# A change to a kernel

A Trainium2 kernel in raw Bass. Each change is traced through the code before it is run; then its result is given, and at the end why.

## The inputs

From the reference program:

~~~python
kernel_name = 'mk_decoder_postln_d1_seqx_r4_f02ba1'
~~~

The reference program's inputs, by name, type and shape:

~~~text
x: float32 [16, 256, 256]
ctx_1024: float32 [16, 256, 256]
itok_BxSx2_0_63: int32 [16, 256, 2]
L0_attn_qkv_weight: float32 [768, 256]
L0_attn_proj_weight: float32 [256, 256]
L0_attn_proj_bias: float32 [256]
L0_xattn_Wq: float32 [256, 256]
L0_xattn_Wk: float32 [256, 256]
L0_xattn_Wv: float32 [256, 256]
L0_xattn_Wo: float32 [256, 256]
L0_xattn_bo: float32 [256]
L0_ffn_U1: float32 [256, 64]
L0_ffn_V1: float32 [64, 1024]
L0_ffn_b1: float32 [1024]
L0_ffn_U2: float32 [1024, 64]
L0_ffn_V2: float32 [64, 256]
L0_ffn_b2: float32 [256]
~~~

## The kernel

This version passes the check below. Parts that the changes do not touch are left out, as marked.

~~~python
from contextlib import ExitStack
import numpy as np
import concourse.bass as bass
from concourse import mybir
F32 = mybir.dt.float32
F32R = mybir.dt.float32r
F16 = mybir.dt.float16
I32 = mybir.dt.int32
U32 = mybir.dt.uint32
ALU = mybir.AluOpType
ACT = mybir.ActivationFunctionType
AX = mybir.AxisListType
P = 128
B, T, C = 16, 256, 256
TT = T // P
CC = C // P
H1, D1 = 32, 8
G1 = P // D1
H2, D2 = 16, 16
PR = 2 * D2
TR = P // 2
SR = PR + D2
NB = 3
HEADS = [8 * c + 2 * e + 4 * s + f for c in range(CC) for e in range(2) for s in range(2) for f in range(2)]
NQ = 8
HC = 4
HP = 32
VW = P + G1
R, F = 64, 1024
FB = 512
NFB = B * T // FB
NF = F // P
SCALE = float(D2) ** -0.5
LN_EPS = 1e-5
DEN_EPS = 1e-15
MAX_UNIT = 256.0
MAX_CLAMP = 1.6e7
MAGIC = 1.5 * 2.0 ** 23
TWO_PI = 2 * np.pi
PI_A = 6.28125
PI_B = float(np.float32(np.float32((TWO_PI - PI_A) * 2 ** 20).round() / 2 ** 20))
PI_C = float(np.float32(TWO_PI - PI_A - PI_B))
HALF_PI = float(np.float32(np.pi / 2))
PI_LOW = 3.1415925
def wait(eng, sem, value):
    if not isinstance(value, int) or value > 0:
        eng.wait_ge(sem, value)
def build(nc, a):
    ctx = ExitStack()
    with ctx:
        def sb(name, shape, dt=F32):
            return ctx.enter_context(nc.sbuf_tensor(name, shape, dt))
        def pb(name, shape, dt=F32):
            return ctx.enter_context(nc.psum_tensor(name, shape, dt))
        def sem(name):
            return ctx.enter_context(nc.semaphore(name))
        def parts(name, shape):
            return sb(name + "_h", shape, F32R), sb(name + "_l", shape, F32R)
# ... lines 59 to 80 left out
        probs = sb("probs", [P, 4, HC, T])
# ... lines 82 to 120 left out
        k_blk = [sb(f"k_blk{i}", [P, HC, 2, T], F16) for i in range(NB)]
# ... lines 122 to 149 left out
        SC = [pb(f"SC{i}", [P, HC, T]) for i in range(2)]
        FR = [pb(f"FR{i}", [P, 512]) for i in range(2)]
        BK = [pb(f"BK{i}", [P, 512]) for i in range(2)]
# ... lines 153 to 182 left out
        s_s1_mm, s_shift_mm, s_s2_mm, s_pv_mm = map(sem, ("s_s1_mm", "s_shift_mm", "s_s2_mm", "s_pv_mm"))
# ... lines 184 to 186 left out
        s_q1_ev, s_kv1_ev, s_k2_ev, s_v2_ev, s_vk_ev, s_lin_ev = map(
            sem, ("s_q1_ev", "s_kv1_ev", "s_k2_ev", "s_v2_ev", "s_vk_ev", "s_lin_ev"))
        s_lint_ev, s_proj_ev, s_x1t_ev, s_q2_ev = map(sem, ("s_lint_ev", "s_proj_ev", "s_x1t_ev", "s_q2_ev"))
        s_max, s_shift_ev, s_exp = map(sem, ("s_max", "s_shift_ev", "s_exp"))
        s_pvc_ev, s_pvd_ev = sem("s_pvc_ev"), sem("s_pvd_ev")
        s_att_ev, s_attt_ev, s_wo_ev, s_x2t_ev, s_p_ev = map(
            sem, ("s_att_ev", "s_attt_ev", "s_wo_ev", "s_x2t_ev", "s_p_ev"))
# ... lines 194 to 207 left out
        def wait_apart(eng, sem, value):
            wait(eng, sem, value)
            eng.sem_inc(s_apart, 1)
        N_W_REST, N_BIAS = 5, 3
        N_K_DMA, N_Q_DMA = 8, 2
        def on(i):
            return 0 <= i < B
        LAST = B - 1
        def flat(ap):
            return ap.rearrange("p a b -> p (a b)")
# ... lines 218 to 223 left out
        N_STAGED = [16, 16, 16, 16, 16, 16, 16, 16, 32, 32]
        KV1, KV1_C1, Q1, K2, V2, P1, Q2, O2, V1, DD2 = range(10)
        N_DVE_LO = 6
        SA, SB = SC
# ... lines 228 to 232 left out
            def load_x_fm(m):
                wait(sp, s_xs, m - 1)
                sp.dma_start(x_fm[:, m % 2], a["x_fm"][m]).then_inc(s_x_fm[m % 2], 16)
            def load_x_tm(m):
                wait(sp, s_proj_ev, m - 1)
                sp.dma_start(x_tm[:, m % 2], a["x_tm"][m]).then_inc(s_x_tm[m % 2], 16)
            def load_c(m):
                wait(sp, s_cs, m - 1)
                sp.dma_start(c_fm[:, m % 2], a["c_fm"][m]).then_inc(s_c_fm[m % 2], 16)
            def place_k(n):
                sp.wait_ge(s_k_rope, n + 1)
                wait(sp, s_s2_mm, NQ * (n - 2))
                for e in range(2):
                    for s in range(2):
                        for f in range(2):
                            src, dst = PR * (e + 2 * s) + D2 * f, TR * s + D2 * f
                            sp.dma_start(
                                k_blk[n % NB][dst:dst + D2].rearrange("p (c e) f t -> p c e f t", e=2)[:, :, e, f],
                                k_rope[src:src + D2]).then_inc(s_k_placed[n % NB], 16)
            def place_q(n):
                sp.wait_ge(s_q_rope, n + 1)
                grp = q_grp[n % NB][:].rearrange("p (c e) t -> p e c t", e=2)
                for s in range(2):
                    src, dst = TR * s + PR, TR * s
                    sp.dma_start(grp[dst:dst + PR, 1], grp[src:src + PR, 0]).then_inc(s_q_placed[n % NB], 16)
            def stage_in(k, dst, name):
                sp.dma_start(dst, a[name]).then_inc(s_stage[k], 16)
# ... lines 260 to 292 left out
            def tables_in(lo, hi, done):
                for i, dst in enumerate((cos_t, sin_t)):
                    sp.dma_start(dst[:, lo:hi], a["rope"][i].rearrange("c h f n -> (c h f) n")[:, lo:hi].unsqueeze(0)
                                 .broadcast_to([8, D2, hi - lo])).then_inc(done, 16)
            def tables_of_pair(k):
                tables_in((2 * k + 2) * T, (2 * k + 4) * T, s_tab_in[k % 2])
            tables_in(0, 2 * T, s_tab_first)
            def keep(q):
                sp.wait_ge(s_x2b, q + 1)
                sp.dma_start(a["x2"][q], x2b[:, q % 2]).then_inc(s_x2_out[q % 2], 16)
# ... lines 303 to 333 left out
            def fetch(i, h):
                sp.dma_start(x2_blk[:, h], a["x2"][bass.ds(2 * i + h, 1)].rearrange("o p t c -> (o p) t c")
                             ).then_inc(s_x2_in[h], 16)
            def ffn_block(i, more=True):
                for h in range(2):
                    if more:
                        sp.wait_ge(s_y3, 2 * i + h + 3)
                        fetch(i + 1, h)
                for h in range(2):
                    sp.wait_ge(s_y, 4 * i + 2 * h + 2)
                    sp.dma_start(a["out"][bass.ds(2 * i + h, 1)].rearrange("o p t c -> (o p) t c"),
                                 y_out[:, h]).then_inc(s_out[h], 16)
# ... lines 346 to 359 left out
        def _(pool):
            def split_in(m, src, dst, loaded, used, s_hi, s_lo):
                pool.wait_ge(loaded[m % 2], 16 * (m // 2 + 1))
                for done, count in used:
                    wait(pool, done, count)
                hi, lo, x = flat(dst[0][:]), flat(dst[1][:]), flat(src[:, m % 2])
                pool.tensor_scalar(hi, x, 1.0, 0.0, ALU.mult, ALU.add).then_inc(s_hi, 1)
                pool.wait_ge(s_hi, m + 1)
                pool.tensor_tensor(lo, x, hi.bitcast(F32), ALU.subtract).then_inc(s_lo, 1)
            def split_x(m):
                split_in(m, x_fm, xs_fm, s_x_fm, ((s_kv1_mm, 2 * m), (s_q1_mm, m)), s_x_hi, s_xs)
            def split_c(m):
                split_in(m, c_fm, cs_fm, s_c_fm, ((s_v2_mm, m), (s_k2_mm, m)), s_c_hi, s_cs)
            def residual_bias(m):
                pool.wait_ge(s_x_tm[m % 2], 16 * (m // 2 + 1))
                if m == 0:
                    pool.wait_ge(s_bias, 16 * N_BIAS)
                pool.tensor_tensor(x_tm[:, m % 2], x_tm[:, m % 2], b_p1[:].unsqueeze(1).broadcast_to([P, TT, C]),
                                   ALU.add).then_inc(s_xb, 1)
            def rope_k(n):
                cos, sin = (t[:, n * T:(n + 1) * T].unsqueeze(1).broadcast_to([P, CC, T]) for t in (cos_t, sin_t))
                if n == 1:
                    pool.wait_ge(s_tab_first, 32)
                if n >= 2 and n % 2 == 0:
                    pool.wait_ge(s_tab_in[(n // 2 - 1) % 2], 32 * ((n // 2 - 1) // 2 + 1))
                pool.wait_ge(s_k2_ev, n + 1)
                pool.tensor_tensor(k_cos[:], k16[:], cos, ALU.mult).then_inc(s_k_part, 1)
                pool.wait_ge(s_k_rot, n + 1)
                pool.tensor_tensor(k_sin[:], k_rot[:], sin, ALU.mult).then_inc(s_k_part, 1)
                if n >= 1:
                    pool.wait_ge(s_k_placed[(n - 1) % NB], 16 * N_K_DMA * ((n - 1) // NB + 1))
                pool.wait_ge(s_k_part, 2 * n + 2)
                pool.tensor_tensor(k_rope[:], k_cos[:], k_sin[:], ALU.add).then_inc(s_k_rope, 1)
            def att_lo(p):
                pool.wait_ge(s_att_hi, p + 1)
                pool.wait_ge(s_att_raw, p + 1)
                pool.tensor_tensor(flat(att_fm[1][:]), flat(att_raw[:]), flat(att_fm[0][:]).bitcast(F32), ALU.subtract
                                   ).then_inc(s_attt_ev, 1)
            def rstd1(n):
                if n == 0:
                    pool.wait_ge(s_half, 1)
                pool.wait_ge(s_ve1, 2 * n + 2)
                pool.tensor_tensor(rs1[:], ve1[:], minus_half[:], ALU.pow).then_inc(s_rs1, 1)
                pool.wait_ge(s_rs1, n + 1)
                pool.tensor_tensor(mr1[:], nm1[:], rs1[:], ALU.mult).then_inc(s_mr1, 1)
            def residual2(n):
                pool.wait_ge(s_x1, 2 * n + 2)
                wait(pool, s_wo_ev, n - 2)
                pool.tensor_tensor(x1b[:, n % NB], x1_tm[:], b_o2[:].unsqueeze(1).broadcast_to([P, TT, C]),
                                   ALU.add).then_inc(s_x1b, 1)
            def norm2(q):
                pool.wait_ge(s_ve2, 2 * q + 2)
                pool.tensor_tensor(rs2[:], ve2[:], minus_half[:], ALU.pow).then_inc(s_rs2, 1)
                pool.wait_ge(s_rs2, q + 1)
                wait(pool, s_x2t_mm, q)
                for t in range(TT):
                    pool.tensor_scalar(x2_tm[:, t], y2[:, t], nm2[:, t:t + 1], rs2[:, t:t + 1],
                                       ALU.add, ALU.mult).then_inc(s_x2, 1)
            def keep_x2(q):
                pool.wait_ge(s_x2, 2 * q + 2)
                wait(pool, s_x2_out[q % 2], 16 * (q // 2))
                pool.tensor_tensor(x2b[:, q % 2], x2_tm[:],
                                   b_ff2[:].unsqueeze(1).broadcast_to([P, TT, C]), ALU.add).then_inc(s_x2b, 1)
            def step(b):
                n, m, p, q = b + 2, b + 3, b - 1, b - 2
                if on(q):
                    norm2(q)
                if on(n):
                    rstd1(n)
                if on(m + 1):
                    split_x(m + 1)
                if on(p):
                    att_lo(p)
                if on(n):
                    rope_k(n)
                if on(q):
                    keep_x2(q)
                if on(n):
                    residual2(n)
                if on(m):
                    residual_bias(m)
                if on(m):
                    split_c(m)
            pool.memset(minus_half[:], -0.5).then_inc(s_half, 1)
            pool.memset(kv1_tm[:], 1.0).then_inc(s_ones, 1)
            for i in range(NB):
                pool.memset(k_blk[i][:].bitcast(F32), 0.0).then_inc(s_k_zeros, 1)
            split_x(0)
            split_c(0)
# ... lines 449 to 452 left out
            def weights_lo(k, done):
                pool.wait_ge(s_w_hi, k + 1)
                src, hi, lo = split[k]
                pool.tensor_tensor(lo, src, hi.bitcast(F32), ALU.subtract).then_inc(done, 1)
            residual_bias(0)
            split_x(1)
            split_c(1)
            weights_lo(Q2, s_qo_lo)
            rstd1(0)
            split_x(2)
            residual2(0)
            rope_k(1)
            residual_bias(1)
            split_c(2)
            weights_lo(O2, s_qo_lo)
            rstd1(1)
            weights_lo(V1, s_ff_lo)
            split_x(3)
            residual2(1)
            weights_lo(DD2, s_ff_lo)
            residual_bias(2)
            for b in range(B):
                step(b)
            norm2(LAST - 1)
            keep_x2(LAST - 1)
            att_lo(LAST)
            norm2(LAST)
            keep_x2(LAST)
            def norm3(i):
                for h in range(2):
                    pool.wait_ge(s_ve3, 4 * i + 2 * h + 2)
                    pool.tensor_tensor(rs3[:, h], ve3[:, h], minus_half[:], ALU.pow).then_inc(s_rs3, 1)
                    wait_apart(pool, s_rs3, 2 * i + h + 1)
                    if not isinstance(i, int) or i > 0:
                        wait_apart(pool, s_out[h], 16 * i)
                    for t in range(TT):
                        pool.tensor_scalar(y_out[:, h, t], y3[:, h, t], nm3[:, h, t:t + 1], rs3[:, h, t:t + 1],
                                           ALU.add, ALU.mult).then_inc(s_y, 1)
            norm3(0)
            with pool.Fori(1, NFB) as i:
                norm3(i)
        @block.scalar
        def _(act):
# ... lines 496 to 502 left out
            def weights_hi(k):
                act.wait_ge(s_stage[k], N_STAGED[k])
                src, hi, _ = split[k]
                act.activation(hi, src, ACT.Copy).then_inc(s_w_hi, 1)
# ... lines 507 to 510 left out
            act.activation(tab[:, 1], red[:, 0], ACT.Sin).then_inc(s_tab, 1)
            act.activation(tab[:, 2], red[:, 0], ACT.Sin, scale=-1.0).then_inc(s_tab, 1)
            act.wait_ge(s_ones, 1)
            def ev_q1(m):
                act.wait_ge(s_q1_mm, m + 1)
                act.activation(q1_fm[:].rearrange("p c t -> p (c t)"), BK[0][:], ACT.Relu).then_inc(s_q1_ev, 1)
            def ev_kv1(m, t, src):
                act.wait_ge(s_kv1_mm, 2 * m + t + 1)
                act.activation(kv1_tm[:, t, :, 0:P], src[:].rearrange("p (c e) -> p c e", e=P),
                               ACT.Relu).then_inc(s_kv1_ev, 1)
            def ev_v2(n, src=BK[0]):
                if n == 0:
                    act.wait_ge(s_v_ones, NB)
                act.wait_ge(s_v2_mm, n + 1)
                act.activation(v_aug[n % NB][:, :, :, 0:D2],
                               src[:].rearrange("p (t h d) -> p t h d", t=TT, h=H2),
                               ACT.Copy).then_inc(s_v2_ev, 1)
            def ev_k2(n, src=FR[0]):
                act.wait_ge(s_k2_mm, n + 1)
                wait(act, s_k_rope, n)
                act.activation(flat(k16[:]), src[:], ACT.Copy).then_inc(s_k2_ev, 1)
            def ev_q2(n, src=FR[0]):
                act.wait_ge(s_q2_mm, n + 1)
                wait(act, s_q_rope, n)
                act.activation(flat(q16[:]), src[:], ACT.Copy).then_inc(s_q2_ev, 1)
            def ev_pv(b, half):
                act.wait_ge(s_pv_mm, NQ * b + NQ // 2 * (half + 1))
                act.activation(o_fm[:, 2 * half:2 * half + 2].rearrange("p q t -> p (q t)"), BK[half][:], ACT.Copy
                               ).then_inc((s_pvc_ev, s_pvd_ev)[half], 1)
            def ev_shift(b):
                act.wait_ge(s_shift_mm, b + 1)
                act.activation(q_grp[b % NB][TR + PR:P], shift_t16[TR + PR:P].unsqueeze(1).broadcast_to([PR, HC, T]),
                               ACT.Copy).then_inc(s_shift_ev, 1)
            def ev_lint(m, src=FR[0]):
                act.wait_ge(s_lint_mm, m + 1)
                act.activation(flat(lin_fm[0][:]), src[:], ACT.Copy).then_inc(s_lin_hi, 1)
            def norm1(n):
                act.wait_ge(s_mr1, n + 1)
                wait(act, s_x1b, n)
                for t in range(TT):
                    act.activation(x1_tm[:, t], y1[:, t], ACT.Identity, bias=mr1[:, t:t + 1],
                                   scale=rs1[:, t:t + 1]).then_inc(s_x1, 1)
            def ev_att(p):
                act.wait_ge(s_att_mm, p + 1)
                act.activation(flat(att_fm[0][:]), BK[1][:], ACT.Copy).then_inc(s_att_hi, 1)
                act.activation(flat(att_raw[:]), BK[1][:], ACT.Copy).then_inc(s_att_raw, 1)
            def ev_x1(n, src=FR[0]):
                act.wait_ge(s_x1t_mm, n + 1)
                act.activation(flat(x1_fm[0][:]), src[:], ACT.Copy).then_inc(s_x1_hi, 1)
            def ev_x2t(q):
                act.wait_ge(s_x2t_mm, q + 1)
                act.activation(x2_fm[:].rearrange("p c t -> p (c t)"), FR[1][:], ACT.Copy).then_inc(s_x2t_ev, 1)
            def ev_p(q):
                act.wait_ge(s_p_mm, q + 1)
                wait(act, s_p_ev, q)
                act.activation(p_hi[R:P], FR[1][R:P, 0:T], ACT.Copy).then_inc(s_p_hi, 1)
                act.activation(p_fm[0:R, q * T:(q + 1) * T], FR[1][0:R, 0:T], ACT.Copy).then_inc(s_p_hi, 1)
            def exp_chunk(b, j):
                if b == 0 and j == 0:
                    act.wait_ge(s_tab_out, 16 * 8)
                    act.wait_ge(s_w_lo, N_DVE_LO)
                    act.wait_ge(s_qo_lo, 2)
                    act.wait_ge(s_ff_lo, 2)
                act.wait_ge(s_s2_mm, NQ * b + j + 1)
                wait(act, s_pv_mm, NQ * b + j - 3)
                act.activation(probs[:, j % 4], SB[:], ACT.Exp, scale=SCALE).then_inc(s_exp, 1)
            def step(b):
                n, m, p, q = b + 2, b + 3, b - 1, b - 2
                if on(p):
                    exp_chunk(p, 7)
                if on(b):
                    ev_shift(b)
                if on(m):
                    ev_kv1(m, 0, FR[1])
                    ev_q1(m)
                if on(b):
                    exp_chunk(b, 0)
                if on(p):
                    ev_pv(p, 1)
                if on(m):
                    ev_kv1(m, 1, FR[0])
                if on(b):
                    exp_chunk(b, 1)
                if on(n):
                    norm1(n)
                if on(n):
                    ev_k2(n)
                if on(b):
                    exp_chunk(b, 2)
                if on(n):
                    ev_x1(n)
                if on(p):
                    ev_att(p)
                if on(b):
                    exp_chunk(b, 3)
                if on(q):
                    ev_x2t(q)
                if on(n):
                    ev_q2(n)
                if on(q):
                    ev_p(q)
                if on(b):
                    exp_chunk(b, 4)
                    ev_pv(b, 0)
                if on(b):
                    exp_chunk(b, 5)
                if on(n):
                    ev_v2(n)
                if on(m):
                    ev_lint(m)
                if on(b):
                    exp_chunk(b, 6)
# ... lines 623 to 635 left out
            norm1(0)
            ev_k2(1, SA0)
            ev_x1(0, SB0)
            weights_hi(DD2)
            ev_v2(1)
            ev_q2(0, SB1)
            ev_lint(1)
            act.preload_act_table(ACT.Exp)
            ev_kv1(2, 0, BK[1])
            ev_kv1(2, 1, FR[1])
            ev_q1(2)
            norm1(1)
            ev_x1(1, FR[1])
            ev_q2(1)
            ev_lint(2, FR[1])
            for b in range(B):
                step(b)
            exp_chunk(LAST, 7)
            ev_pv(LAST, 1)
            act.sem_inc(s_gelu, 4)
            def gelu(i, f):
                wait(act, s_u2_mm, NF * i + f + 1)
                act.wait_ge(s_h_mm, NF * i + f + 1)
                act.activation(gel[:, f % 4], SC[f % 4 // 2][:].rearrange("p h t -> p (h t)")[
                    :, FB * (f % 2):FB * (f % 2) + FB], ACT.Gelu_apprx_tanh,
                    bias=b_ff1[:, f:f + 1]).then_inc(s_gelu, 1)
            def ev_qf(i):
                act.wait_ge(s_u2_mm, NF * i + NF + 4)
                act.activation(qf_fm[0][:], FR[0][:], ACT.Copy).then_inc(s_qf_hi, 1)
            gelu(0, 0)
            gelu(0, 1)
            ev_att(LAST)
            gelu(0, 2)
# ... lines 669 to 682 left out
        def _(dve):
# ... lines 684 to 700 left out
            def weights_lo(k):
                dve.wait_ge(s_w_hi, k + 1)
                src, hi, lo = split[k]
                dve.tensor_tensor(lo, src, hi.bitcast(F32), ALU.subtract).then_inc(s_w_lo, 1)
# ... lines 705 to 709 left out
            dve.wait_ge(s_red, 1)
            dve.tensor_scalar(red[:, 1], red[:, 1], PI_LOW, -PI_LOW, ALU.min, ALU.max).then_inc(s_ang, 1)
            for k in (Q1, K2, V2):
                weights_lo(k)
# ... lines 714 to 716 left out
            def vk(n, src=FR[1]):
                dve.wait_ge(s_vk_mm, n + 1)
                dve.tensor_tensor(vk_sb[:], src[:, 0:CC * VW].rearrange("p (c e) -> p c e", c=CC),
                                  vk_mask[:].unsqueeze(1).broadcast_to([P, CC, VW]), ALU.mult).then_inc(s_vk_ev, 1)
# ... lines 721 to 735 left out
            def turn_halves(dst, src, s_rot):
                dve.stream_shuffle(dst[:].bitcast(U32), src[:].bitcast(U32), [i ^ (D2 // 4) for i in range(32)]
                                   ).then_inc(s_rot, 1)
            def k_halves(n):
                dve.wait_ge(s_k2_ev, n + 1)
                turn_halves(k_rot, k16, s_k_rot)
            def rope_k_first():
                cos, sin = (t[:, 0:T].unsqueeze(1).broadcast_to([P, CC, T]) for t in (cos_t, sin_t))
                dve.wait_ge(s_tab_first, 32)
                dve.tensor_tensor(k_cos[:], k16[:], cos, ALU.mult).then_inc(s_k_part, 1)
                dve.wait_ge(s_k_rot, 1)
                dve.tensor_tensor(k_sin[:], k_rot[:], sin, ALU.mult).then_inc(s_k_part, 1)
                dve.wait_ge(s_k_part, 2)
                dve.tensor_tensor(k_rope[:], k_cos[:], k_sin[:], ALU.add).then_inc(s_k_rope, 1)
            def rope_q(n):
                dve.wait_ge(s_q2_ev, n + 1)
                turn_halves(rot, q16, s_q_rot)
                if n == 0:
                    dve.wait_ge(s_q_zeros, NB)
                if n >= 2 and n % 2 == 0:
                    dve.wait_ge(s_tab_in[(n // 2 - 1) % 2], 32 * ((n // 2 - 1) // 2 + 1))
                cos, sin = (t[:, n * T:(n + 1) * T].unsqueeze(1).broadcast_to([P, CC, T]) for t in (cos_t, sin_t))
                dve.tensor_tensor(q_cos[:], q16[:], cos, ALU.mult).then_inc(s_q_part, 1)
                dve.wait_ge(s_q_rot, n + 1)
                dve.tensor_tensor(q_sin[:], rot[:], sin, ALU.mult).then_inc(s_q_part, 1)
            def rope_q_sum(n):
                wait(dve, s_s2_mm, NQ * (n - 2))
                dve.wait_ge(s_q_part, 2 * n + 2)
                dve.tensor_tensor(q_grp[n % NB][:].rearrange("p (c e) t -> p e c t", e=2)[:, 0], q_cos[:], q_sin[:],
                                  ALU.add).then_inc(s_q_rope, 1)
            def lint(n, src=FR[0]):
                dve.wait_ge(s_lin_hi, n + 1)
                dve.tensor_tensor(flat(lin_fm[1][:]), src[:], flat(lin_fm[0][:]).bitcast(F32), ALU.subtract
                                  ).then_inc(s_lint_ev, 1)
            def add1(n, src=FR[1]):
                dve.wait_ge(s_proj_mm, n + 1)
                dve.wait_ge(s_xb, n + 1)
                wait(dve, s_x1, 2 * n)
                dve.tensor_tensor(y1[:], src[:].rearrange("p (t c) -> p t c", t=TT), x_tm[:, n % 2], ALU.add
                                  ).then_inc(s_proj_ev, 1)
            def stats(y, ready, st, s_st, mv, s_mv, base):
                dve.wait_ge(*ready)
                for t in range(TT):
                    dve.bn_stats(st[:, t], y[:, t]).then_inc(s_st, 1)
                for t in range(TT):
                    wait_apart(dve, s_st, base + t + 1)
                    dve.bn_aggr(mv[:, t], st[:, t]).then_inc(s_mv, 1)
                dve.wait_ge(s_mv, base + TT)
            def stats1(n):
                stats(y1, (s_proj_ev, n + 1), st1, s_st1, mv1, s_mv1, 2 * n)
                dve.tensor_scalar(ve1[:], mv1[:, :, 1], LN_EPS, None, ALU.add).then_inc(s_ve1, 1)
                dve.tensor_scalar(nm1[:], mv1[:, :, 0], -1.0, None, ALU.mult).then_inc(s_ve1, 1)
            def ev_x1(n, src=FR[0]):
                dve.wait_ge(s_x1_hi, n + 1)
                dve.tensor_tensor(flat(x1_fm[1][:]), src[:], flat(x1_fm[0][:]).bitcast(F32), ALU.subtract
                                  ).then_inc(s_x1t_ev, 1)
            def ev_p(p):
                dve.wait_ge(s_p_hi, 2 * p + 2)
                dve.tensor_tensor(p_fm[R:P, p * T:(p + 1) * T], FR[1][R:P, 0:T], p_hi[R:P].bitcast(F32),
                                  ALU.subtract).then_inc(s_p_ev, 1)
            def row_max(b, c, src=SA):
                t, q = c // HC, c % HC
                dve.wait_ge(s_s1_mm, NQ * b + c + 1)
                dve.tensor_reduce(nmax[:, t, :, 2 * q:2 * q + 2], src[:].rearrange("p (s f) t -> p s f t", s=2),
                                  AX.X, ALU.max, negate=True).then_inc(s_max, 1)
            def shift(b):
                dve.wait_ge(s_max, NQ * b + NQ)
                dve.tensor_scalar(nmax_c[:], nmax[:], MAX_CLAMP, -MAX_CLAMP, ALU.min, ALU.max).then_inc(s_shift_part, 1)
                dve.wait_ge(s_shift_part, 2 * b + 1)
                src = nmax_c[:].rearrange("p t u h -> p (t u) h")
                out = shift16[:].rearrange("p t (u z h) -> p (t u) z h", u=2, z=NQ)
                dve.tensor_scalar(out[:, :, 6], src, 1.0 / MAX_UNIT, None, ALU.mult).then_inc(s_shift_part, 1)
                dve.wait_ge(s_shift_part, 2 * b + 2)
                dve.scalar_tensor_tensor(out[:, :, 7], out[:, :, 6], -MAX_UNIT, src,
                                         ALU.mult, ALU.add).then_inc(s_shift, 1)
            def ev_shift(b):
                dve.wait_ge(s_shift_mm, b + 1)
                dve.tensor_copy(q_grp[b % NB][PR:2 * PR], shift_t16[PR:2 * PR].unsqueeze(1).broadcast_to([PR, HC, T])
                                ).then_inc(s_shift_ev, 1)
            def att_norm(p):
                o = [t[:].rearrange("p (h r) -> p h r", r=HP) for t in (FR[1], BK[1])]
                for k, t in enumerate((1, 0)):
                    dve.wait_ge(s_ot_mm, 2 * p + k + 1)
                    dve.reciprocal(rden2[:, t], o[t][:, :, D2]).then_inc(s_rden2, 1)
                for k, t in enumerate((1, 0)):
                    dve.wait_ge(s_rden2, 2 * p + k + 1)
                    dve.tensor_tensor(lin_tm[:, t].rearrange("p (h d) -> p h d", h=H2), o[t][:, :, 0:D2],
                                      rden2[:, t].unsqueeze(2).broadcast_to([P, H2, D2]), ALU.mult
                                      ).then_inc(s_att_ev, 1)
            def add2(p):
                dve.wait_ge(s_wo_mm, p + 1)
                dve.wait_ge(s_x1b, p + 1)
                wait(dve, s_x2, 2 * p)
                dve.tensor_tensor(y2[:], BK[1][:].rearrange("p (t c) -> p t c", t=TT), x1b[:, p % NB], ALU.add
                                  ).then_inc(s_wo_ev, 1)
            def stats2(p):
                stats(y2, (s_wo_ev, p + 1), st2, s_st2, mv2, s_mv2, 2 * p)
                dve.tensor_scalar(ve2[:], mv2[:, :, 1], LN_EPS, None, ALU.add).then_inc(s_ve2, 1)
                dve.tensor_scalar(nm2[:], mv2[:, :, 0], -1.0, None, ALU.mult).then_inc(s_ve2, 1)
            def step(b):
                n1, n, m, p, q = b + 1, b + 2, b + 3, b - 1, b - 2
                if on(n):
                    add1(n)
                if on(b):
                    ev_shift(b)
                if on(n1):
                    row_max(n1, 0)
                if on(q):
                    stats2(q)
                if on(n1):
                    row_max(n1, 1)
                if on(n):
                    stats1(n)
                if on(n1):
                    row_max(n1, 2)
                if on(p):
                    att_norm(p)
                if on(n1):
                    row_max(n1, 3)
                if on(n):
                    k_halves(n)
                if on(n):
                    ev_x1(n)
                if on(m):
                    vk(m)
                if on(n1):
                    row_max(n1, 4)
                if on(n):
                    rope_q(n)
                if on(q):
                    ev_p(q)
                if on(n1):
                    row_max(n1, 5)
                if on(p):
                    add2(p)
                if on(m):
                    lin(m)
                if on(n1):
                    row_max(n1, 6)
                if on(n):
                    rope_q_sum(n)
                if on(m):
                    lint(m)
                if on(n1):
                    row_max(n1, 7)
                    shift(n1)
# ... lines 882 to 898 left out
            row_max(0, 1, SB)
            stats1(1)
            vk(2, BK[1])
            row_max(0, 2)
            lin(2, (BK[1], BK[0]))
            row_max(0, 3, SB)
            ev_x1(1, FR[1])
            row_max(0, 4)
            rope_q(1)
            rope_q_sum(1)
            row_max(0, 5, SB)
            lint(2, FR[1])
            row_max(0, 6)
            row_max(0, 7, SB)
            shift(0)
            for b in range(B):
                step(b)
            dve.sem_inc(s_qf_ev, 1)
            dve.sem_inc(s_y3, 2)
            stats2(LAST - 1)
            att_norm(LAST)
            add2(LAST)
            ev_p(LAST - 1)
            stats2(LAST)
            ev_p(LAST)
            def ffn_block(i):
                dve.wait_ge(s_qf_hi, i + 1)
                dve.tensor_tensor(qf_fm[1][:], FR[0][:], qf_fm[0][:].bitcast(F32), ALU.subtract
                                  ).then_inc(s_qf_ev, 1)
                for h in range(2):
                    dve.wait_ge(s_ff_mm, 2 * i + h + 1)
                    dve.wait_ge(s_x2_in[h], 16 * (i + 1))
                    if not isinstance(i, int) or i > 0:
                        dve.wait_ge(s_y, 4 * i - 2 + 2 * h)
                    dve.tensor_tensor(y3[:, h], BK[h][:].rearrange("p (t c) -> p t c", t=TT), x2_blk[:, h], ALU.add
# ... lines 934 to 942 left out
        def _(pe):
            def product(out, lhs, rhs, chunks=range(CC)):
                for c in chunks:
                    for k, (i, j) in enumerate(((0, 0), (0, 1), (1, 0))):
                        mm = pe.matmul(out, lhs(i, c), rhs(j, c), start=(c + k == 0), stop=(c + k == CC + 1))
                return mm
            def feature_major(out, w, col, x):
                for o in range(CC):
                    mm = product(out[:, o * T:(o + 1) * T],
                                 lambda i, c: w[i][:, c, col + o * P:col + (o + 1) * P], lambda i, c: x[i][:, c])
                return mm
            def q1(m):
                if m >= 3:
                    pe.wait_ge(s_v2_ev, m - 1)
                feature_major(BK[0], w_q1, 0, xs_fm).then_inc(s_q1_mm, 1)
            def kv1(m, t, out):
                if t == 0:
                    pe.wait_ge(s_xs, m + 1)
                    if m >= 3:
                        pe.wait_ge(s_proj_ev, m)
                product(out[:], lambda i, c: xs_fm[i][:, c, t * P:(t + 1) * P],
                        lambda i, c: w_kv1[i][:, c]).then_inc(s_kv1_mm, 1)
            def kv1_first():
                pe.wait_ge(s_xs, 1)
                for c in range(CC):
                    pe.wait_ge(s_w_lo, KV1 + c + 1)
                    for t in range(TT):
                        mm = product((FR[1], FR[0])[t][:], lambda i, c: xs_fm[i][:, c, t * P:(t + 1) * P],
                                     lambda i, c: w_kv1[i][:, c], chunks=(c,))
                        if c == CC - 1:
                            mm.then_inc(s_kv1_mm, 1)
            def project(dst, src, w, t):
                return product(dst[:, t * C:(t + 1) * C], lambda i, c: src[i][:, c, t * P:(t + 1) * P],
                               lambda i, c: w[i][:, c])
            def k2(n, out=FR[0]):
                pe.wait_ge(s_cs, n + 1)
                if on(n + 1) and n >= 2:
                    pe.wait_ge(s_kv1_ev, 2 * (n + 1) + 2)
                feature_major(out, w_k2, 0, cs_fm).then_inc(s_k2_mm, 1)
            def v2(n, out=BK[0]):
                if n >= 2:
                    pe.wait_ge(s_pvc_ev, n - 1)
                for t in range(TT):
                    mm = project(out, cs_fm, w_v2, t)
                mm.then_inc(s_v2_mm, 1)
            def vk(m, p=-1, out=FR[1]):
                pe.wait_ge(s_kv1_ev, 2 * m + 2)
                if on(p):
                    pe.wait_ge(s_att_ev, 2 * p + 2)
                for c in range(CC):
                    for t in range(TT):
                        mm = pe.matmul(out[:, c * VW:(c + 1) * VW], kv1_tm[:, t, c, 0:P], kv1_tm[:, t, CC + c],
                                       start=(t == 0), stop=(t == TT - 1))
                mm.then_inc(s_vk_mm, 1)
            def lin(m, t, out):
                if t == 0:
                    pe.wait_ge(s_q1_ev, m + 1)
                    pe.wait_ge(s_vk_ev, m + 1)
                    if m >= 3:
                        pe.wait_ge(s_q2_ev, m)
                elif m >= 5:
                    pe.wait_ge(s_p_ev, m - 4)
                for c in range(CC):
                    mm = pe.matmul(out[:, c * VW:(c + 1) * VW], q1_fm[:, c, t * P:(t + 1) * P], vk_sb[:, c],
                                   start=True, stop=True)
                mm.then_inc(s_lin_mm, 1)
            def turn(dst, src, done):
                for c in range(CC):
                    for t in range(TT):
                        mm = pe.transpose(dst[:, c * T + t * P:c * T + (t + 1) * P], src[:, t, c * P:(c + 1) * P],
                                          ident[:])
                mm.then_inc(done, 1)
            def lin_t(m, out=FR[0]):
                pe.wait_ge(s_lin_ev, 2 * m + 2)
                turn(out, lin_tm, s_lint_mm)
            def proj1(m, out=FR[1]):
                pe.wait_ge(s_lint_ev, m + 1)
                for t in range(TT):
                    mm = project(out, lin_fm, w_p1, t)
                mm.then_inc(s_proj_mm, 1)
            def x1_t(n, out=FR[0]):
                pe.wait_ge(s_x1, 2 * n + 2)
                if n >= 2:
                    pe.wait_ge(s_k2_ev, n + 1)
                turn(out, x1_tm, s_x1t_mm)
            def q2(n, out=FR[0]):
                pe.wait_ge(s_x1t_ev, n + 1)
                feature_major(out, w_q2, 0, x1_fm).then_inc(s_q2_mm, 1)
            def scores1(n, c):
                t, q = c // HC, c % HC
                out = SC[c % 2] if n == 0 else SA
                if n == 0 and c == 0:
                    pe.wait_ge(s_k_const, 16 * 2 * NB)
                if c == 0:
                    pe.wait_ge(s_k_placed[n % NB], 16 * N_K_DMA * (n // NB + 1))
                    pe.wait_ge(s_q_rope, n + 1)
                if c == 1:
                    pe.wait_ge(s_q_placed[n % NB], 16 * N_Q_DMA * (n // NB + 1))
                wait(pe, s_max, NQ * n + c if n > 0 else c - 1)
                for s in range(2):
                    rows = slice(TR * s, TR * s + SR)
                    mm = pe.matmul(out[:, 2 * s:2 * s + 2].rearrange("p h t -> p (h t)"),
                                   q_grp[n % NB][rows, q, t * P:(t + 1) * P],
                                   k_blk[n % NB][rows, q].rearrange("p f t -> p (f t)"), start=True, stop=True)
                mm.then_inc(s_s1_mm, 1)
            def shift_t(b):
                if b == 0:
                    pe.wait_ge(s_w_rest, 16 * N_W_REST)
                    pe.wait_ge(s_q2_ev, 2)
                pe.wait_ge(s_shift, b + 1)
                if on(b + 2):
                    pe.wait_ge(s_lint_ev, b + 3)
                else:
                    pe.wait_ge(s_q2_ev, B)
                for t in range(TT):
                    mm = pe.transpose(shift_t16[:, t * P:(t + 1) * P], shift16[:, t], ident16[:])
                mm.then_inc(s_shift_mm, 1)
            def scores2(b, j):
                q, t = j // 2, j % 2
                if j == 0:
                    pe.wait_ge(s_shift_ev, 2 * b + 2)
                wait(pe, s_exp, NQ * b + j)
                for f in range(2):
                    for s in range(2):
                        rows = slice(TR * s, TR * (s + 1))
                        mm = pe.matmul(SB[:, 2 * s + f], k_blk[b % NB][rows, q, f, t * P:(t + 1) * P],
                                       q_grp[b % NB][rows, q], start=True, stop=True)
                mm.then_inc(s_s2_mm, 1)
            def pv(b, j):
                q, t = j // 2, j % 2
                pe.wait_ge(s_exp, NQ * b + j + 1)
                if j == 0:
                    pe.wait_ge(s_v2_ev, min(b + 2, B))
                    if on(b + 3):
                        pe.wait_ge(s_q1_ev, b + 4)
                if j == 4:
                    wait(pe, s_wo_ev, b)
                for k in range(HC):
                    mm = pe.matmul(BK[q // 2][HP * k:HP * (k + 1), (q % 2) * T:(q % 2 + 1) * T],
                                   v_aug[b % NB][:, t, HC * q + k], probs[:, j % 4, k],
                                   start=(t == 0), stop=(t == TT - 1))
                mm.then_inc(s_pv_mm, 1)
            def o_t(p, t):
                if t == 1:
                    pe.wait_ge(s_pvc_ev, p + 1)
                    pe.wait_ge(s_pvd_ev, p + 1)
                elif on(p + 4):
                    pe.wait_ge(s_kv1_ev, 2 * (p + 4) + 1)
                elif p + 4 == B:
                    pe.wait_ge(s_proj_ev, B)
                else:
                    pe.wait_ge(s_p_ev, p - 1)
                for q in range(H2 // HC):
                    mm = pe.transpose((FR[1], BK[1])[t][:, q * P:(q + 1) * P], o_fm[:, q, t * P:(t + 1) * P], ident[:])
                mm.then_inc(s_ot_mm, 1)
            def att_t(p):
                pe.wait_ge(s_att_ev, 2 * p + 2)
                turn(BK[1], lin_tm, s_att_mm)
            def wo(p):
                if p == 0:
                    pe.wait_ge(s_qo_lo, 2)
                pe.wait_ge(s_attt_ev, p + 1)
                for t in range(TT):
                    mm = project(BK[1], att_fm, w_o2, t)
                mm.then_inc(s_wo_mm, 1)
            def x2_t(q):
                pe.wait_ge(s_x2, 2 * q + 2)
                if on(q + 5):
                    pe.wait_ge(s_vk_ev, q + 6)
                if q == LAST:
                    pe.wait_ge(s_p_ev, LAST)
                turn(FR[1], x2_tm, s_x2t_mm)
            def p_ff(q):
                pe.wait_ge(s_x2t_ev, q + 1)
                for c in range(CC):
                    mm = pe.matmul(FR[1][:, 0:T], w_u1[:, c], x2_fm[:, c], start=(c == 0), stop=(c == CC - 1))
                mm.then_inc(s_p_mm, 1)
# ... lines 1120 to 1212 left out
            pe.wait_ge(s_early_const, 32)
            pe.wait_ge(s_k2_ev, 1)
            lin_t(0, SA0)
            kv1(1, 1, SB1)
            pe.wait_ge(s_w_lo, P1 + 1)
            pe.wait_ge(s_v2_ev, 1)
            proj1(0, SA1)
            q1(1)
# ... lines 1221 to 1229 left out
            kv1(2, 0, BK[1])
            pe.wait_ge(s_k2_ev, 2)
            pe.wait_ge(s_proj_ev, 1)
            scores1(0, 0)
            kv1(2, 1, FR[1])
# ... lines 1235 to 1237 left out
            scores1(0, 2)
            pe.wait_ge(s_v2_ev, 2)
            q1(2)
            vk(2, out=BK[1])
            scores1(0, 3)
            x1_t(1, FR[1])
            scores1(0, 4)
            lin(2, 0, BK[1])
            lin(2, 1, BK[0])
            scores1(0, 5)
            q2(1)
            scores1(0, 6)
            lin_t(2, FR[1])
            scores1(0, 7)
            proj1(2)
            for b in range(B):
                step(b)
            scores2(LAST, 7)
            pv(LAST, 6)
            pv(LAST, 7)
            o_t(LAST, 1)
            o_t(LAST, 0)
            pe.sem_inc(s_u2_mm, 4)
            pe.wait_ge(s_ff_lo, 2)
            def h_ff(i, f):
                wait_apart(pe, s_gelu, NF * i + f + 1)
                out = SC[f % 4 // 2][:].rearrange("p h t -> p (h t)")[:, FB * (f % 2):FB * (f % 2) + FB]
                for k in range(2):
                    mm = pe.matmul(out, w_v1[k][:, f * P:(f + 1) * P], p_fm[:, bass.ds(i * FB, FB)],
                                   start=(k == 0), stop=(k == 1))
                mm.then_inc(s_h_mm, 1)
            def u2_ff(i, f):
                for k in range(2):
                    pe.wait_ge(s_gelu, NF * i + f + k + 5)
                    if f + k == 0:
                        pe.wait_ge(s_qf_ev, i + 1)
                    pe.matmul(FR[0][R * k:R * k + R, :], w_u2[:, f + k], gel[:, (f + k) % 4],
                              start=(f == 0), stop=(f == NF - 2)).then_inc(s_u2_mm, 1)
            def v2_ff(i):
                pe.wait_ge(s_qf_ev, i + 2)
                for h in range(2):
                    pe.wait_ge(s_y3, 2 * i + h + 1)
                    for t in range(TT):
                        tok = slice((2 * h + t) * P, (2 * h + t + 1) * P)
                        for k, (a_, b_) in enumerate(((0, 0), (0, 1), (1, 0))):
                            mm = pe.matmul(BK[h][:, t * C:(t + 1) * C], qf_fm[a_][:, tok], w_d2[b_][:],
                                           start=(k == 0), stop=(k == 2))
                    mm.then_inc(s_ff_mm, 1)
            def ffn_block(i):
                pe.wait_ge(s_p_ev, 2 * i + 2)
                for f in range(0, NF, 2):
                    h_ff(i, f)
                    h_ff(i, f + 1)
                    if f == 4:
                        v2_ff(i - 1)
                    if f >= 2:
                        u2_ff(i, f - 2)
                u2_ff(i, NF - 2)
            pe.wait_ge(s_p_ev, 2)
            h_ff(0, 0)
            h_ff(0, 1)
# ... lines 1299 to 1317 left out
def kernel(**inputs):
    import concourse.bacc as bacc
    from concourse.bass_utils import run_bass_kernel_spmd
    def chunks(w):
        return np.ascontiguousarray(w.reshape(-1, P, w.shape[1]).transpose(1, 0, 2))
    get = {k: np.asarray(v) for k, v in inputs.items()}
    x, c = get["x"], get["ctx_1024"]
    rows, heads = np.arange(P), np.arange(G1)
# ... lines 1326 to 1332 left out
    arrays = {
# ... lines 1334 to 1356 left out
        "freq": np.tile(np.repeat(inv_freq, B), 2).reshape(P, 1).astype(np.float32),
# ... lines 1358 to 1360 left out
    aps = {k: nc.dram_tensor(f"in_{k}", v.shape, mybir.dt.from_np(v.dtype), kind="ExternalInput").ap()
           for k, v in arrays.items()}
    aps["rope"] = nc.dram_tensor("rope_tables", (2, 2, 2, 4, B * T), F16, kind="Internal").ap()
    aps["x2"] = nc.dram_tensor("x2_kept", (B, P, TT, C), F32, kind="Internal").ap()
    aps["out"] = nc.dram_tensor("out_0", (B, P, TT, C), F32, kind="ExternalOutput").ap()
# ... lines 1366 to 1370 left out
~~~

## The check

Each version is built for the chip and then run in the instruction-level simulator with its race detector on. The run must end, and the outputs must be finite and agree with the reference within bounds. A version can fail by a data race, a semaphore race, a deadlock, NaN or inf, wrong values, a read of memory that it has not written, or a refusal by the build. The simulator fills memory that was never written with NaN and refuses most reads of bytes that still belong to an earlier tile.

## Change 1, to the kernel above

~~~diff
--- before.py
+++ after.py
@@ -471,10 +471,20 @@
             residual2(1)
             weights_lo(DD2, s_ff_lo)
             residual_bias(2)
-            for b in range(B):
+            for b in range(B - 3):
                 step(b)
-            norm2(LAST - 1)
-            keep_x2(LAST - 1)
+            norm2(LAST - 4)
+            rstd1(LAST)
+            att_lo(LAST - 3)
+            rope_k(LAST)
+            keep_x2(LAST - 4)
+            residual2(LAST)
+            norm2(LAST - 3)
+            keep_x2(LAST - 3)
+            for p in (LAST - 2, LAST - 1):
+                att_lo(p)
+                norm2(p)
+                keep_x2(p)
             att_lo(LAST)
             norm2(LAST)
             keep_x2(LAST)
@@ -573,7 +583,8 @@
                     act.wait_ge(s_ff_lo, 2)
                 act.wait_ge(s_s2_mm, NQ * b + j + 1)
                 wait(act, s_pv_mm, NQ * b + j - 3)
-                act.activation(probs[:, j % 4], SB[:], ACT.Exp, scale=SCALE).then_inc(s_exp, 1)
+                src = SA if b == LAST and j % 2 == 0 else SB
+                act.activation(probs[:, j % 4], src[:], ACT.Exp, scale=SCALE).then_inc(s_exp, 1)
             def step(b):
                 n, m, p, q = b + 2, b + 3, b - 1, b - 2
                 if on(p):
@@ -648,8 +659,44 @@
             ev_x1(1, FR[1])
             ev_q2(1)
             ev_lint(2, FR[1])
-            for b in range(B):
+            for b in range(B - 3):
                 step(b)
+            b = B - 3
+            exp_chunk(b - 1, 7)
+            ev_shift(b)
+            ev_k2(LAST, FR[1])
+            exp_chunk(b, 0)
+            act.wait_ge(s_pv_mm, NQ * b)
+            ev_v2(LAST)
+            ev_pv(b - 1, 1)
+            exp_chunk(b, 1)
+            norm1(LAST)
+            exp_chunk(b, 2)
+            ev_x1(LAST)
+            ev_att(b - 1)
+            exp_chunk(b, 3)
+            ev_x2t(b - 2)
+            ev_q2(LAST)
+            ev_p(b - 2)
+            exp_chunk(b, 4)
+            ev_pv(b, 0)
+            exp_chunk(b, 5)
+            exp_chunk(b, 6)
+            for b in (LAST - 1, LAST):
+                exp_chunk(b - 1, 7)
+                ev_shift(b)
+                ev_x2t(b - 2)
+                exp_chunk(b, 0)
+                ev_p(b - 2)
+                exp_chunk(b, 1)
+                ev_pv(b - 1, 1)
+                exp_chunk(b, 2)
+                exp_chunk(b, 3)
+                ev_att(b - 1)
+                exp_chunk(b, 4)
+                ev_pv(b, 0)
+                exp_chunk(b, 5)
+                exp_chunk(b, 6)
             exp_chunk(LAST, 7)
             ev_pv(LAST, 1)
             act.sem_inc(s_gelu, 4)
@@ -911,11 +958,51 @@
             row_max(0, 6)
             row_max(0, 7, SB)
             shift(0)
-            for b in range(B):
+            for b in range(B - 3):
                 step(b)
+            b = B - 3
+            add1(LAST)
+            ev_shift(b)
+            row_max(b + 1, 0)
+            stats2(b - 2)
+            row_max(b + 1, 1)
+            stats1(LAST)
+            k_halves(LAST)
+            row_max(b + 1, 2)
+            att_norm(b - 1)
+            row_max(b + 1, 3)
+            ev_x1(LAST)
+            row_max(b + 1, 4)
+            ev_p(b - 2)
+            rope_q(LAST)
+            rope_q_sum(LAST)
+            row_max(b + 1, 5)
+            add2(b - 1)
+            row_max(b + 1, 6)
+            stats2(b - 1)
+            row_max(b + 1, 7)
+            shift(b + 1)
+            b = LAST - 1
+            ev_shift(b)
+            row_max(LAST, 0)
+            row_max(LAST, 1)
+            ev_p(b - 2)
+            row_max(LAST, 2)
+            att_norm(b - 1)
+            for c in range(3, 6):
+                row_max(LAST, c)
+            add2(b - 1)
+            row_max(LAST, 6)
+            stats2(b - 1)
+            row_max(LAST, 7)
+            shift(LAST)
+            ev_shift(LAST)
+            ev_p(LAST - 2)
+            att_norm(LAST - 1)
+            add2(LAST - 1)
+            stats2(LAST - 1)
             dve.sem_inc(s_qf_ev, 1)
             dve.sem_inc(s_y3, 2)
-            stats2(LAST - 1)
             att_norm(LAST)
             add2(LAST)
             ev_p(LAST - 1)
@@ -981,7 +1068,7 @@
                 feature_major(out, w_k2, 0, cs_fm).then_inc(s_k2_mm, 1)
             def v2(n, out=BK[0]):
                 if n >= 2:
-                    pe.wait_ge(s_pvc_ev, n - 1)
+                    pe.wait_ge(s_pvc_ev, n - 1 if n < LAST else n - 2)
                 for t in range(TT):
                     mm = project(out, cs_fm, w_v2, t)
                 mm.then_inc(s_v2_mm, 1)
@@ -1061,18 +1148,19 @@
                 q, t = j // 2, j % 2
                 if j == 0:
                     pe.wait_ge(s_shift_ev, 2 * b + 2)
-                wait(pe, s_exp, NQ * b + j)
+                wait(pe, s_exp, NQ * b + j - (b == LAST))
+                out = SA if b == LAST and j % 2 == 0 else SB
                 for f in range(2):
                     for s in range(2):
                         rows = slice(TR * s, TR * (s + 1))
-                        mm = pe.matmul(SB[:, 2 * s + f], k_blk[b % NB][rows, q, f, t * P:(t + 1) * P],
+                        mm = pe.matmul(out[:, 2 * s + f], k_blk[b % NB][rows, q, f, t * P:(t + 1) * P],
                                        q_grp[b % NB][rows, q], start=True, stop=True)
                 mm.then_inc(s_s2_mm, 1)
             def pv(b, j):
                 q, t = j // 2, j % 2
                 pe.wait_ge(s_exp, NQ * b + j + 1)
                 if j == 0:
-                    pe.wait_ge(s_v2_ev, min(b + 2, B))
+                    pe.wait_ge(s_v2_ev, b + 2 if b < LAST - 2 else B)
                     if on(b + 3):
                         pe.wait_ge(s_q1_ev, b + 4)
                 if j == 4:
@@ -1089,9 +1177,9 @@
                 elif on(p + 4):
                     pe.wait_ge(s_kv1_ev, 2 * (p + 4) + 1)
                 elif p + 4 == B:
-                    pe.wait_ge(s_proj_ev, B)
+                    pe.wait_ge(s_k2_ev, B)
                 else:
-                    pe.wait_ge(s_p_ev, p - 1)
+                    pe.wait_ge(s_p_ev, min(p, LAST - 1))
                 for q in range(H2 // HC):
                     mm = pe.transpose((FR[1], BK[1])[t][:, q * P:(q + 1) * P], o_fm[:, q, t * P:(t + 1) * P], ident[:])
                 mm.then_inc(s_ot_mm, 1)
@@ -1250,8 +1338,100 @@
             lin_t(2, FR[1])
             scores1(0, 7)
             proj1(2)
-            for b in range(B):
+            for b in range(B - 3):
                 step(b)
+            b = B - 3
+            scores1(b + 1, 0)
+            scores2(b - 1, 7)
+            shift_t(b)
+            pe.wait_ge(s_proj_ev, B)
+            k2(LAST, FR[1])
+            v2(LAST)
+            scores1(b + 1, 1)
+            scores2(b, 0)
+            pv(b - 1, 6)
+            pv(b - 1, 7)
+            scores1(b + 1, 2)
+            scores2(b, 1)
+            o_t(b - 1, 1)
+            o_t(b - 1, 0)
+            scores1(b + 1, 3)
+            scores2(b, 2)
+            pv(b, 0)
+            pv(b, 1)
+            x1_t(LAST)
+            att_t(b - 1)
+            scores1(b + 1, 4)
+            scores2(b, 3)
+            x2_t(b - 2)
+            q2(LAST)
+            p_ff(b - 2)
+            scores1(b + 1, 5)
+            scores2(b, 4)
+            pv(b, 2)
+            pv(b, 3)
+            wo(b - 1)
+            scores1(b + 1, 6)
+            scores2(b, 5)
+            scores1(b + 1, 7)
+            scores2(b, 6)
+            pv(b, 4)
+            pv(b, 5)
+            b = LAST - 1
+            scores1(LAST, 0)
+            scores2(b - 1, 7)
+            shift_t(b)
+            x2_t(b - 2)
+            p_ff(b - 2)
+            scores1(LAST, 1)
+            scores2(b, 0)
+            pv(b - 1, 6)
+            pv(b - 1, 7)
+            scores1(LAST, 2)
+            scores2(b, 1)
+            o_t(b - 1, 1)
+            o_t(b - 1, 0)
+            scores1(LAST, 3)
+            scores2(b, 2)
+            pv(b, 0)
+            pv(b, 1)
+            att_t(b - 1)
+            scores1(LAST, 4)
+            scores2(b, 3)
+            scores1(LAST, 5)
+            scores2(b, 4)
+            pv(b, 2)
+            pv(b, 3)
+            wo(b - 1)
+            scores1(LAST, 6)
+            scores2(b, 5)
+            scores1(LAST, 7)
+            scores2(b, 6)
+            pv(b, 4)
+            pv(b, 5)
+            scores2(LAST - 1, 7)
+            shift_t(LAST)
+            x2_t(LAST - 2)
+            p_ff(LAST - 2)
+            scores2(LAST, 0)
+            pv(LAST - 1, 6)
+            pv(LAST - 1, 7)
+            scores2(LAST, 1)
+            scores2(LAST, 2)
+            o_t(LAST - 1, 1)
+            o_t(LAST - 1, 0)
+            pv(LAST, 0)
+            scores2(LAST, 3)
+            pv(LAST, 1)
+            att_t(LAST - 1)
+            scores2(LAST, 4)
+            pv(LAST, 2)
+            scores2(LAST, 5)
+            pv(LAST, 3)
+            wo(LAST - 1)
+            scores2(LAST, 6)
+            pv(LAST, 4)
+            pv(LAST, 5)
             scores2(LAST, 7)
             pv(LAST, 6)
             pv(LAST, 7)
~~~

### Trace

1. Hunks, with B = 16, LAST = 15, NQ = 8, NB = 3.
- Pool tail: steps 13..15 unrolled; `keep_x2` for 12 and 13 move earlier (`s_x2`, x2_tm).
- ACT `exp_chunk`: for b = 15 and even j reads SA.
- ACT tail: `ev_k2(15, FR[1])`, `ev_v2(15)` early behind `s_pv_mm >= 104`; `ev_x2t`, `ev_p` early in steps 14, 15.
- DVE tail: `stats2` follows `add2`; `k_halves(15)`, `rope_q_sum(15)`, `ev_p` moved.
- PE `v2`: n = 15 waits `s_pvc_ev >= 13`.
- `scores2`: b = 15 waits one exp fewer, alternates SA/SB.
- `pv`: `s_v2_ev >= 16` from b = 13.
- `o_t`: p = 12 waits `s_k2_ev >= 16`; later `s_p_ev >= min(p, 14)`.
- PE tail unrolled; touches FR[0], FR[1], BK[0], BK[1], SA, SB.
The PE `step`, the SP order and the shape and home of `shift_t16` are left out.

2. Call counts. Pool: norm2 and keep_x2 0..10 in the loop, then 11..15; att_lo 12..15; rope_k, rstd1, residual2 15. ACT: exp 12/7 through 15/7, ev_x2t and ev_p 11, 12, 13, ev_att 12, 13, 14. DVE: stats2 11, 12, 13, 14, then 15; ev_p 11..15; row_max for 14 and 15, eight each. PE: scores1 14, 15; pv 12/6 through 15/7; x2_t, p_ff 11..13. Every counter keeps its total and index order.

3. SA/SB alternation. scores2(15,0) writes SA after `s_shift_ev >= 32`, which follows `shift(15)` and its wait `s_max >= 128`, so row_max has finished reading SA. scores2(15,j) waits `s_exp >= 119 + j`, meaning exp(15,j-2), the reader of the same buffer, is done. For j = 1 the count 120 is exp(14,7), last reader of SB. `h_ff` waits `s_gelu >= 1`; `act.sem_inc(s_gelu, 4)` comes after `ev_pv(15,1)`'s wait `s_pv_mm >= 128`, which follows pv(15,7)'s `s_exp >= 128`. Both buffers are released by then. probs slots keep `s_pv_mm >= 8b + j - 3`.

4. FR[1], step 13. add1(15) reads; k2(15) writes after `s_proj_ev >= 16`; ev_k2(15) reads; o_t(12,0) waits `s_k2_ev >= 16`. att_norm(12) reads; x2_t(11) comes after att_t(12)'s `s_att_ev >= 26` on PE. p_ff(11) waits `s_x2t_ev >= 12`. ACT ev_p(11), then DVE ev_p(11) on `s_p_hi >= 24`. Closed link by link.

5. FR[1], step 14. Does x2_t(12) overwrite FR[1] while DVE ev_p(11) reads it? x2_t(12) has only `s_x2 >= 26` (on(17) is false). Chain: norm2(12) waits `s_ve2 >= 26`, from stats2(12), which waits `s_wo_ev >= 13` from add2(12), issued on DVE after ev_p(11). Also shift_t(14) waits `s_shift >= 15`, and DVE waits on its own `s_q_rot`, `s_q_part`, `s_st2` between. The Trainium skill, PSUM — Partial Sum Buffer, calls the VectorE queue strict FIFO; completion of ev_p(11) before a much later increment relies on that queue. For x2_t(13) the previous accessor is att_norm(13), covered by att_t(13)'s `s_att_ev >= 28`. o_t(13,0) waits `s_p_ev >= 13` (ev_p(12)), o_t(14,0) `>= 14` (ev_p(13)), o_t(15,0) `>= 14`. DVE's ev_p(14) comes after att_norm(15), so x2_t(14) belongs to the left-out tail; its `s_x2 >= 30` follows stats2(14), after att_norm(14).

6. BK[0]. v2(15) waits `s_pvc_ev >= 13`: ev_pv(12,0), last reader. pv(12,4..7) write BK[1]. pv(13,0) waits `s_v2_ev >= 16`, ev_v2(15). pv(14,0) and pv(15,0) follow o_t(13,1), o_t(14,1), whose `s_pvc_ev >= 14`, `>= 15` cover ev_pv(13,0), ev_pv(14,0). Both printed after those o_t calls.

7. v_aug[0]. ev_v2(15) overwrites slot 15 % 3 = 0, read by pv(12,*). `act.wait_ge(s_pv_mm, 104)` is pv(12,7). Deadlock? pv(12,7) needs `s_exp >= 104`, exp(12,7), earlier on ACT; v2(15) precedes it on PE. Satisfied. cs_fm for k2/v2(15): `s_cs >= 16`, split_c(15) in pool step 12.

8. k16 and rope. ev_k2(15) waits `s_k_rope >= 15` (pool step 12, after `s_k_rot >= 15`). Pool rope_k(15) waits `s_k2_ev >= 16`, `s_k_rot >= 16`; k_halves(15) sits before att_norm(12) on DVE and needs only ev_k2(15). att_lo(12) precedes rope_k(15) and needs ev_att(12), att_t(12), att_norm(12); none needs rope_k(15). rstd1(15) precedes att_lo(12), so norm1(15) on ACT, before exp(13,2), is reached: stats1(15) needs row_max(14,1), scores1(14,1), after v2(15). PE's x1_t(15) follows pv(13,1), which needs exp(13,1), before norm1(15). No cycle.

9. rope_q_sum(15) writes q_grp[0] after `s_s2_mm >= 104`, scores2(12,7). rope_q(15) waits `s_q2_ev >= 16`; q2(15) precedes scores1(14,5) on PE, and scores1(14,5) waits `s_max >= 117`, row_max(14,4), which is before rope_q on DVE. DVE ev_p(11) needs p_ff(11), also before scores1(14,5). Progress holds.

10. FR[0]. x1_t(15) writes FR[0]; shift_t(13) waits `s_lint_ev >= 16`, so lint(15)'s read is over. If shift_t16 lives in FR[0], scores2(13,0)'s `s_shift_ev >= 28` precedes x1_t(15). q2(15) waits `s_x1t_ev >= 16`; shift_t(14) waits `s_q2_ev >= 16`.

11. norm2 hazards. ve2/nm2: stats2(12) rewrites what norm2(11) reads; add2(12) waits `s_x2 >= 24`, both x2_tm writes of norm2(11). Same for add2(13) `>= 26`, add2(14) `>= 28`. x2_tm against x2_t: norm2(12) waits `s_x2t_mm >= 12`. x2_tm against keep_x2(q-1) on pool: two waited pool instructions lie between for q = 13, 14, 15, on the same partitions per core. rs2 rewrite follows keep_x2's `s_x2` wait. x2_fm: ev_x2t(12) waits x2_t(12), after p_ff(11); matmuls complete in program order per the same page.

12. Liveness, steps 14 and 15. x2_t(12) needs norm2(12), behind residual2(15) (`s_x1 >= 32`, `s_wo_ev >= 13`): add2(12) waits `s_x1b >= 13` only, and wo(12) needs att_lo(12). Fine. keep_x2(12) waits `s_x2_out[0] >= 96`, keep(10) on SP; keep_x2(13) waits for keep(11), keep_x2(14) for keep(12); place_k(15) needs rope_k(15), which precedes keep_x2(11), as in the old order. ACT ev_x2t(12) before exp(14,0): x2_t(12) precedes scores2(14,0). p_ff(12) waits ev_x2t(12), which follows ev_shift(14), satisfied by shift_t(14). x2_t(13) needs norm2(13): att_lo(13), stats2(13) in DVE step 14, `s_x2t_mm >= 13`. scores2(15,2) needs `s_exp >= 121`, exp(15,0). o_t(14,1) needs ev_pv(14,1), after exp(15,1), which needs scores2(15,1), issued earlier. All met.

13. BK[1]. pv(13,4) waits `s_wo_ev >= 13`, add2(12), preceded on DVE by row_max(14,5), whose scores1 is earlier. pv(14,4) `>= 14`, pv(15,4) `>= 15` alike; wo(p) waits att_lo(p), which waits both ev_att reads. att_t(p) waits att_norm(p). lin_tm rewrite by att_norm(13) follows o_t(13), after att_t(12).

14. Weighing. No fault appears in the printed lines. The riskiest new access is x2_t(12) writing FR[1] with no direct wait on ev_p(11); it is closed by `pe.wait_ge(s_x2, 2 * q + 2)` through norm2(12), stats2(12) and add2(12). A race report there or a stall against the unseen SP order are the remaining possibilities. The forecast is a pass.

Verdict before the run: it passes the check (chance of passing: 72 in 100).

### Result

The version passed the check. It also gave the right result on a Trainium2 chip.

## Why change 1 passed

A near version deadlocked:

~~~text
DeadlockException: Deadlock detected!
simulate(): machine quiescent with 34 timeline(s) still parked — deadlock:
  core 0 I-1084: parked on SemWait { wait: SyncWait { sync_type: semaphore, id: 217, ant_name: Some("s_ve1"), wait_mode: sem_ge_imm, wait_value: Some(32), wait_reg: None }, receive_overhead_ns: 35 }
  core 0 I-2064: parked on SemWait { wait: SyncWait { sync_type: semaphore, id: 172, ant_name: Some("s_s2_mm"), wait_mode: sem_ge_imm, wait_value: Some(105), wait_reg: None }, receive_overhead_ns: 4 }
[cut]
~~~

From that version to this one:

~~~diff
--- before.py
+++ after.py
@@ -1069,5 +1069,5 @@
             def v2(n, out=BK[0]):
                 if n >= 2:
-                    pe.wait_ge(s_pvc_ev, n - 1)
+                    pe.wait_ge(s_pvc_ev, n - 1 if n < LAST else n - 2)
                 for t in range(TT):
                     mm = project(out, cs_fm, w_v2, t)
@@ -1161,5 +1161,5 @@
                 pe.wait_ge(s_exp, NQ * b + j + 1)
                 if j == 0:
-                    pe.wait_ge(s_v2_ev, min(b + 2, B))
+                    pe.wait_ge(s_v2_ev, b + 2 if b < LAST - 2 else B)
                     if on(b + 3):
                         pe.wait_ge(s_q1_ev, b + 4)
~~~

The fragile place is `v2(LAST)`, pulled to the front of PE's step 13. A count of k on `s_pvc_ev` means `ev_pv(k - 1, 0)` is done. The near version's `n - 1` asks for 14, which is ev_pv(13,0). That needs `s_pv_mm >= 108`, pv(13,3), and PE issues it after `v2(LAST)`, so PE waits on its own later work.

The message fits, though it names no function. I-2064 on `s_s2_mm` 105 is likely exp_chunk(13,0), whose scores2(13,0) sits behind `v2(LAST)`. I-1084 on `s_ve1` 32 is likely rstd1(15): stats1(15) follows row_max(14,1), which needs scores1(14,1), also behind it.

`n - 1 if n < LAST else n - 2` asks for 13, ev_pv(12,0), raised in step 12. The second hunk plays no part in the deadlock: it raises the wait of pv(13,0) on `s_v2_ev` from 15 to 16, a direct wait on ev_v2(15), which reads BK[0] before pv(13,0) writes it. In the original, ACT's `step` places `ev_v2(n)` after `ev_pv(b, 0)`, so v2(n) likely ran after pv(b,3); the PE `step` is left out.

BK[0] stays safe through another line. Its last printed reader is ev_v2(14). scores2(12,7) waits `s_exp >= 103`, exp(12,6), issued on ACT after ev_v2(14). The Trainium skill, PSUM — Partial Sum Buffer, calls that queue strict FIFO.

The deciding rule comes from the code: a wait's count must be raised by work that does not depend on instructions behind the waiter in its own queue.

The trace in hindsight. The forecast was right. Step 6 found the deciding count, 13, but closed BK[0] by a wrong cause. False in step 6: "ev_pv(12,0), last reader". ACT's `step(12)` runs ev_v2(14), which reads BK[0], after ev_pv(12,0); scores2(12,7)'s `s_exp >= 103` and shift_t(13)'s `s_lint_ev >= 16` cover that read. Step 14 ranked x2_t(12) on FR[1] riskiest, while the near run broke at `v2(LAST)`. Step 11 skipped q = 12, where residual2(15) and the `pow` lie between. Steps 5 (x2_t(14) in the tail), 10 (`shift_t16`) and 12 (SP order) rested on left-out lines. The simulator run settles both doubts of step 14 for the check: no race report on FR[1] and no stall against SP.

To carry over. When a hand-unrolled tail moves an instruction earlier in its engine's queue, recount each wait it carries: name the instruction that raises that count and check that it does not depend on work now behind the waiter. Then list the buffer's readers again, since the lowered count may no longer cover the last one.
